# A change to a kernel

A Trainium2 kernel in raw Bass. Each change is traced through the code before it is run; then its result is given, and at the end why.

## The inputs

From the reference program:

~~~python
kernel_name = 'mk_audio_tower_d1_tok_audfeat1024_r4_1b0c00'
~~~

The reference program's inputs, by name, type and shape:

~~~text
x: float32 [16, 375, 256]
L0_tok_W: float32 [256, 768]
L0_tok_b: float32 [256]
L0_attn_Wi: float32 [768, 256]
L0_attn_conv_w: float32 [384, 1, 4]
L0_attn_conv_b: float32 [384]
L0_attn_Wg: float32 [768, 384]
L0_attn_bg: float32 [768]
L0_attn_forget_base: float32 [384]
L0_attn_Wo: float32 [256, 384]
L0_ffn_w1: float32 [1024, 256]
L0_ffn_b1: float32 [1024]
L0_ffn_w2: float32 [256, 1024]
L0_ffn_b2: float32 [256]
~~~

## The kernel

This version passes the check below. Parts that the changes do not touch are left out, as marked.

~~~python
from contextlib import ExitStack
import concourse.bass as bass
from concourse import mybir
ALU = mybir.AluOpType
ACT = mybir.ActivationFunctionType
F32 = mybir.dt.float32
F32R = mybir.dt.float32r
P = 128
NSEQ = 16
T_IN = 375
DIM = 256
SHIFTS = (0, 3, 6)
T = T_IN - SHIFTS[-1]
NH = 3
TP = T + 1
TT = 123
NT = T // TT
KX = DIM // P
HID = 384
KH = HID // P
FF = 1024
KF = FF // P
PART = ((0, 6), (6, 8))
# ... lines 24 to 29 stand in the diff
S_CONVW, S_CONVB, S_BG, S_BASE, S_B1 = 0, 12, 15, 21, 24
S_COLS = 32
WARM_UP, KEEP_WARM = 19, 12
SP_STEPS, SP_TERMS, SP_SPLIT = 20, 9, 2
# ... lines 34 to 36 left out
BANK_T2 = (2, 3)
# ... lines 38 to 40 left out
BANK_T1 = (7, 0)
BANK_T1_FIRST = (5, 6)
BANK_T1_SECOND = (0, 1)
BANK_ALPHA = (2, 3)
BANK_E_NEXT_LAST = (7, 0, 1, 2, 3, 5, 6, 4)
BANK_ATT_LAST = (7, 0, 1)
BANK_T2_LAST = (7, 0)
BANK_E_LAST = (6, 4, 1, 2, 3, 5, 6, 4)
BANK_FFN_LAST = {-2: (2, 3, 5), -1: (7, 0, 1)}
BANK_U = (7, 0, 1)
BANK_GATE = (2, 3, 4)
GATE_ORDER = (2, 0, 1)
BANK_ATT = (5, 6, 4)
BANK_FFN = 2
def need(eng, sem, value):
    if isinstance(value, int) and value <= 0:
        return
    eng.wait_ge(sem, value)
# ... lines 59 to 62 left out
def tok_banks(n):
    return BANK_TOK_SECOND if at(n, 1) else BANK_TOK
def e_banks(n):
    return BANK_E_NEXT_LAST if at(n, NSEQ - 2) else BANK_E_LAST if at(n, NSEQ - 1) else BANK_E
def at(i, k):
    return isinstance(i, int) and i == k
def tower(nc, xT, wtokT, wiT, wgT, woT, w1T, w2T, params, rows, out):
    with ExitStack() as ctx:
        def sb(name, shape, dt=F32):
            return ctx.enter_context(nc.sbuf_tensor(name, shape, dt))
# ... lines 73 to 79 stand in the diff
        w1_sign = sb("w1_sign", [P, KX, FF], F32R)
        w2_sign = sb("w2_sign", [P, KF, DIM], F32R)
        par = sb("par", [P, S_COLS])
        row = sb("row", [P, 2, DIM])
# ... lines 84 to 87 left out
        sp = sb("sp", [P, 6, KH])
        ident = sb("ident", [P, P])
        ones = sb("ones", [P, P])
# ... lines 91 to 103 stand in the diff
        var_eps = [sb(f"var_eps{j}", [P, NT]) for j in (0, 1)]
        rstd = [sb(f"rstd{j}", [P, NT]) for j in (0, 1)]
        xa_h, xa_l = sb("xa_h", [P, KX, TP], F32R), sb("xa_l", [P, KX, TP], F32R)
        xb_h, xb_l = sb("xb_h", [P, KX, TP], F32R), sb("xb_l", [P, KX, TP], F32R)
# ... lines 108 to 123 stand in the diff
        in_wi, in_wg, in_wo = sem("in_wi"), sem("in_wg"), sem("in_wo")
        in_w1, in_w2, in_par, in_row = sem("in_w1"), sem("in_w2"), sem("in_par"), sem("in_row")
        out_stored = [sem("out_stored0"), sem("out_stored1")]
        consts_ready, ident_zero, ident_ready, pads_ready = (
            sem("consts_ready"), sem("ident_zero"), sem("ident_ready"), sem("pads_ready"))
        w_hi, w_lo, wi_lo, wg_lo = sem("w_hi"), sem("w_lo"), sem("wi_lo"), sem("wg_lo")
        sp_step, sp_exp = sem("sp_step"), sem("sp_exp")
        signs_ready = sem("signs_ready")
        folded = sem("folded")
# ... lines 133 to 138 stand in the diff
        veps_ready, rstd_ready = [sem("veps1"), sem("veps2")], [sem("rstd1"), sem("rstd2")]
        xn1_ready, t1_done, xa_hi, xa_lo = sem("xn1_ready"), sem("t1_done"), sem("xa_hi"), sem("xa_lo")
        gi_done = sem("gi_done")
        tap0_ready, taps, u_hi, u_lo = sem("tap0_ready"), sem("taps"), sem("u_hi"), sem("u_lo")
        gate_ready = sem("gate_ready")
        fg_done, tanh_ready = sem("fg_done"), sem("tanh_ready")
        decay_ready, sq_ready, ln_ready, beta_ready = (
            sem("decay_ready"), sem("sq_ready"), sem("ln_ready"), sem("beta_ready"))
        v_ready, xt_ready, scanned, y_ready, y_hi, y_lo = (
            sem("v_ready"), sem("xt_ready"), sem("scanned"), sem("y_ready"), sem("y_hi"), sem("y_lo"))
        att_done, h2_ready = sem("att_done"), sem("h2_ready")
        xn2_ready, t2_done, xb_hi, xb_lo = sem("xn2_ready"), sem("t2_done"), sem("xb_hi"), sem("xb_lo")
        ff1_done, g_ready, g_hi, g_lo = sem("ff1_done"), sem("g_ready"), sem("g_hi"), sem("g_lo")
        ffn_done, ffn_scaled, outb_ready, out_ready = (
            sem("ffn_done"), sem("ffn_scaled"), sem("outb_ready"), sem("out_ready"))
        def raw(a):
            return a.bitcast(F32)
        def steps(body):
            for i in range(NSEQ):
                body(i, i % 2)
        def ffn_tile(n, t):
# ... lines 160 to 165 stand in the diff
            return n + 1 if n < 2 else 2 * n - 1 + (tiles.stop == NT)
        def exists(i):
            return not isinstance(i, int) or 0 <= i < NSEQ
# ... lines 169 to 205 left out
        def _(pool):
# ... lines 207 to 216 left out
            def split_x(n, p):
# ... lines 218 to 223 stand in the diff
                                   ALU.pow).then_inc(rstd_ready[which], 1)
            def residual(n, p):
                if at(n, 0):
                    pool.wait_ge(h2_ready, NT)
# ... lines 228 to 233 stand in the diff
                    ins = pool.tensor_tensor(outb[0:TT, p, t], h[0:TT, n % NH, t], row[0:TT, 1], ALU.add)
                ins.then_inc(outb_ready, 1)
                if at(n, 0):
                    rsqrt(0, 1)
# ... lines 238 to 248 stand in the diff
                    finish(i - 1, 1 - p)
            def finish(n, p):
                pool.wait_ge(outb_ready, n + 1)
                pool.wait_ge(ffn_scaled, n + 1)
                pool.tensor_tensor(outb[0:TT, p], outb[0:TT, p], ffn_s[0:TT], ALU.add).then_inc(out_ready, 1)
            def fold_w2():
                half = KF * DIM // 2
# ... lines 256 to 273 left out
            pool.tensor_tensor(wi_l[:, :, :].rearrange("p a b -> p (a b)"), stage_i,
                               raw(wi_h[:, :, :]).rearrange("p a b -> p (a b)"), ALU.subtract).then_inc(wi_lo, 1)
            rsqrt(0, 0)
# ... lines 277 to 283 stand in the diff
            pool.wait_ge(xn1_ready, 2 * NT)
# ... lines 285 to 289 left out
        def _(act):
# ... lines 291 to 303 left out
                act.activation(staged[:, :], staged[:, :], ACT.Abs).then_inc(abs_ready, 1)
# ... lines 305 to 313 stand in the diff
                hi_part(tok_wh[:, js], tok_raw[:, js], in_tok[k])
            x_part(1, 1)
            hi_part(wi_h[:, :, :].rearrange("p a b -> p (a b)"), stage_i, in_wi)
            hi_part(wg_h[:, :, :].rearrange("p a b -> p (a b)"), stage_c, in_wg)
            signs(w1_sign, stage_a, in_w1)
            def xa_parts(n, banks):
                for c in range(KX):
# ... lines 321 to 327 stand in the diff
                    if c == 0:
                        need(act, v_ready, n - 1)
                        need(act, u_lo, 3 * n)
                    act.activation(uc[:, n % 2, c], ps[:, BANK_U[c], 0:T], ACT.Identity,
                                   scale=par[:, S_CONVW + TAPS * c + 3:S_CONVW + TAPS * c + 4],
                                   bias=par[:, S_CONVB + c:S_CONVB + c + 1]).then_inc(tap0_ready, 1)
            def gate_gelu(n, p, chunks=GATE_ORDER):
                act.wait_ge(gi_done, 6 * n + 2 * KH)
                need(act, y_ready, n - 1)
                for c in chunks:
# ... lines 338 to 343 stand in the diff
            def gates_tanh(n, ms=range(2 * KH)):
                for m in ms:
                    act.wait_ge(fg_done, 6 * n + m + 1)
                    if m == 0:
# ... lines 348 to 353 stand in the diff
            def xb_parts(n, banks=BANK_T2):
                for c in range(KX):
                    act.wait_ge(t2_done, 2 * n + c + 1)
# ... lines 357 to 359 left out
            def decays(n):
                act.preload_act_table_set("natural_log_exp_and_others")
                for c in range(KH):
                    act.wait_ge(tanh_ready, 6 * n + c + 1)
                    act.activation(decay[:, n % 2, c], decay[:, n % 2, c], ACT.Exp, scale=decay_c[:, c:c + 1],
                                   bias=decay_c[:, c:c + 1]).then_inc(decay_ready, 1)
                if at(n, NSEQ - 1):
                    xb_parts(n - 1)
# ... lines 368 to 373 stand in the diff
                               bias=ln_bias[:, 0:1]).then_inc(ln_ready, 1)
                act.wait_ge(ln_ready, n + 1)
                act.activation(beta[:, :, :], beta[:, :, :], ACT.Exp, scale=0.5).then_inc(beta_ready, 1)
            def ffn_gelu(n, half, chunks=None):
                for c in chunks or range(*parts(n)[half]):
# ... lines 379 to 381 left out
                    act.activation(g[:, c], ps[:, e_banks(n)[c], 0:T], ACT.Gelu, scale=alpha1[:, c:c + 1],
                                   bias=par[:, S_B1 + c:S_B1 + c + 1]).then_inc(g_ready, 1)
            def ffn_hi(n, half):
# ... lines 385 to 401 stand in the diff
            magnitudes(1, stage_a)
            last_tap(0)
            u_parts(0)
# ... lines 405 to 407 left out
            def first(i, p):
# ... lines 409 to 420 left out
                decays(0)
# ... lines 422 to 427 stand in the diff
                decays(n)
# ... lines 429 to 441 left out
            def body(i, p):
# ... lines 443 to 461 left out
                gate_gelu(i + 1, 1 - p, GATE_ORDER[:1])
# ... lines 463 to 471 stand in the diff
            for part in range(len(parts(n))):
# ... lines 473 to 476 left out
        def _(dve):
# ... lines 478 to 518 left out
            def add_tok(n, p, tiles=range(NT)):
                for t in tiles:
                    dve.wait_ge(tok_done, 3 * n + t + 1)
                    if t == 0:
                        need(dve, outb_ready, n - NH + 1)
                    dve.tensor_tensor(h[0:TT, n % NH, t], ps[0:TT, tok_banks(n)[t], 0:DIM], row[0:TT, 0],
# ... lines 525 to 530 stand in the diff
                dve.wait_ge(bn_ready[which], 3 * n + tiles.stop)
                dve.tensor_tensor(mo[:, :, 0:2], st[:, :, 1:3], st[:, :, 4:6], ALU.add).then_inc(sums_ready[which], 1)
                dve.tensor_tensor(mo[:, :, 2], st[:, :, 1], st[:, :, 4], ALU.subtract).then_inc(sums_ready[which], 1)
# ... lines 534 to 543 left out
            def norm(n, p, which, xn, ready, transposed, tiles=slice(0, NT)):
                dve.wait_ge(rstd_ready[which], norm_step(n, which, tiles))
                need(dve, transposed, 2 * n)
                for t in range(NT)[tiles]:
                    dve.tensor_scalar(xn[0:TT, t], h[0:TT, n % NH, t], mean[which][0:TT, t:t + 1],
                                      rstd[which][0:TT, t:t + 1], ALU.subtract, ALU.mult).then_inc(ready, 1)
# ... lines 550 to 557 stand in the diff
                        if d == 1:
                            dve.wait_ge(tap0_ready, 3 * n + c + 1)
                        else:
                            dve.wait_ge(taps, 9 * n + 3 * (d - 2) + c + 1)
# ... lines 562 to 598 left out
            def recur(n, chunks=range(KH)):
                dve.wait_ge(xt_ready, n + 1)
                for c in chunks:
                    dve.tensor_tensor_scan(state[:, c], decay[:, n % 2, c], state[:, c], 0.0, ALU.mult,
                                           ALU.add).then_inc(scanned, 1)
            def gated(n, p):
                dve.wait_ge(scanned, 3 * n + 3)
                dve.wait_ge(gate_ready, 3 * n + 3)
# ... lines 607 to 613 stand in the diff
                    dve.wait_ge(g_hi_last, half)
                elif at(n, NSEQ - 1):
                    dve.wait_ge(g_hi, 2 * (n + 1) + (1 if half == 0 else 2))
# ... lines 617 to 619 left out
            def add_att(n, p):
                banks = BANK_ATT_LAST if at(n, NSEQ - 1) else BANK_ATT
# ... lines 622 to 629 left out
            def scale_ffn(n):
                dve.wait_ge(ffn_done, n + 1)
                need(dve, out_ready, n)
                for t in range(NT):
                    ins = dve.tensor_tensor(ffn_s[0:TT, t], ffn_tile(n, t), alpha2[0:TT, :], ALU.mult)
                ins.then_inc(ffn_scaled, 1)
            def wg_low(k):
                dve.wait_ge(w_hi, 4)
                dve.tensor_tensor(wg_l[:, k], stage_c[:, k * 2 * HID:(k + 1) * 2 * HID], raw(wg_h[:, k]),
                                  ALU.subtract).then_inc(wg_lo, 1)
            dve.wait_ge(in_row, 16)
# ... lines 641 to 653 stand in the diff
            def first(i, p):
# ... lines 655 to 666 left out
            def last(i, p):
# ... lines 668 to 686 left out
                def gated_chunk(c):
                    dve.wait_ge(scanned, 3 * n + 1 + c)
                    if c == 0:
                        dve.wait_ge(gate_ready, 3 * n + 3)
# ... lines 691 to 697 stand in the diff
                scale_chunk(1)
# ... lines 699 to 708 left out
                low_chunk(2)
# ... lines 710 to 716 stand in the diff
                if at(i, 0):
                    return first(i, p)
                if at(i, NSEQ - 1):
                    return last(i, p)
                input_term(i)
                if at(i, 1):
# ... lines 723 to 740 stand in the diff
                xa_low(i + 1, BANK_T1)
# ... lines 742 to 745 left out
                conv(i + 1, (1,))
# ... lines 747 to 754 stand in the diff
            p = n % 2
            xb_low(n, BANK_T2_LAST)
# ... lines 757 to 773 left out
        def _(pe):
            def split_product(acc, pairs, first=True, last=True):
                for k, (a, b) in enumerate(pairs):
                    ins = pe.matmul(acc, a, b, start=(first and k == 0), stop=(last and k == len(pairs) - 1))
                return ins
            def busy(bank, n):
                for _ in range(n):
# ... lines 781 to 788 stand in the diff
                pe.wait_ge(x_hi, 1)
# ... lines 790 to 798 left out
                for t in range(NT):
                    for j in range(NJ // 2):
                        add(t, j, (2,))
                pe.wait_ge(w_lo, 2)
                for t in range(NT):
# ... lines 804 to 820 stand in the diff
                    ins.then_inc(tok_done, 1)
            def transposes(n, xn, ready, banks, done):
                for t in range(NT):
                    pe.wait_ge(ready, 3 * n + t + 1)
                    for c in range(KX):
                        ins = pe.transpose(ps[:, banks[c], t * TT:(t + 1) * TT], xn[0:TT, t, c * P:(c + 1) * P],
                                           ident[0:TT, 0:TT])
                        if t == NT - 1:
                            ins.then_inc(done, 1)
# ... lines 830 to 879 left out
            def D(n, prev):
                banks = BANK_ATT_LAST if at(n, NSEQ - 1) else BANK_ATT
                for t in range(NT):
# ... lines 883 to 892 left out
# ... lines 893 to 899 stand in the diff
                    ins.then_inc(att_done, 1)
            def E(n, half):
                for c in range(*parts(n)[half]):
                    if at(n, NSEQ - 2):
                        held = {0: 1, 1: 2, 2: 3, 5: 4, 6: 5, 7: 6}
                        if c in held:
                            pe.wait_ge(tanh_ready, 6 * (n + 1) + held[c])
                    elif c < 3 and exists(n + 1):
                        pe.wait_ge(tanh_ready, 6 * (n + 1) + 4 + c)
# ... lines 909 to 915 stand in the diff
# ... lines 916 to 918 left out
                        ins = split_product(ps[:, e_banks(n)[c], 0:TP], [(w, xb_h[:, k]), (w, xb_l[:, k])],
# ... lines 920 to 948 left out
            def F_last(n, ks):
# ... lines 950 to 958 left out
                for t in range(NT):
                    for k in (2, 3):
                        if t == 0:
                            pe.wait_ge(g_lo, 2 * n + k + 3)
                        ins = split_product(ffn_tile(n, t), ffn_pairs(t, *parts(n)[k]), False, k == 3)
                    ins.then_inc(ffn_done, 1)
            pe.wait_ge(consts_ready, 1)
            busy(BANK_FFN, WARM_UP)
# ... lines 967 to 973 stand in the diff
# ... lines 974 to 976 left out
# ... lines 977 to 983 stand in the diff
                    B(1, -1, range(KH, 2 * KH))
                    return
                if at(i, NSEQ - 1):
# ... lines 987 to 993 stand in the diff
# ... lines 994 to 996 left out
# ... lines 997 to 1003 stand in the diff
                C_forget(i)
                C_input(i)
                if at(i, 1):
# ... lines 1007 to 1009 left out
                    for c in range(KF):
                        ins = pe.matmul(ps[:, BANK_ALPHA[0], 2 * c:2 * c + 2], stage_a[:, c * P:(c + 1) * P],
                                        ones[:, 0:2], start=True, stop=True)
                    ins.then_inc(alpha_sum, 1)
                    pe.matmul(ps[:, BANK_ALPHA[1], 0:DIM], ones[:, :], stage_b[:, 0:DIM], start=True,
                              stop=True).then_inc(alpha_sum, 1)
                    pe.wait_ge(w_lo, 3)
                    A(2, (0,))
# ... lines 1018 to 1030 stand in the diff
                F(i - 1)
# ... lines 1032 to 1039 left out
def kernel(x, L0_tok_W, L0_tok_b, L0_attn_Wi, L0_attn_conv_w, L0_attn_conv_b, L0_attn_Wg, L0_attn_bg,
# ... lines 1041 to 1043 left out
    from concourse.bass_utils import run_bass_kernel_spmd
# ... lines 1045 to 1052 stand in the diff
        "woT": chunked(np.asarray(L0_attn_Wo).T, KH),
        "w1T": chunked(np.asarray(L0_ffn_w1).T, KX),
        "w2T": chunked(np.asarray(L0_ffn_w2).T, KF),
        "params": np.ascontiguousarray(np.concatenate(
            [conv_w, cols(L0_attn_conv_b), cols(L0_attn_bg), cols(L0_attn_forget_base), cols(L0_ffn_b1)], axis=1)),
        "rows": np.ascontiguousarray(np.stack([np.asarray(L0_tok_b), np.asarray(L0_ffn_b2)])),
# ... lines 1059 to 1065 stand in the diff
~~~

## The check

Each version is built for the chip and then run in the instruction-level simulator with its race detector on. The run must end, and the outputs must be finite and agree with the reference within bounds. A version can fail by a data race, a semaphore race, a deadlock, NaN or inf, wrong values, a read of memory that it has not written, or a refusal by the build. The simulator fills memory that was never written with NaN and refuses most reads of bytes that still belong to an earlier tile. The race detector takes semaphore waits and drains, with what follows from them, as order. Queue order serves between TensorE's matmuls and transposes, except in the row-tile case below; on another engine it does not order a compute instruction's write after an earlier compute instruction's read, whatever the distance. It also counts as data races, when nothing orders them, two engines on one PSUM bank and 32-partition quadrant, reads included; two matmuls from different row tiles of one tiling mode into one bank and quadrant; and two Pool instructions in which different Q7 cores both read or both write the same 16 partitions, the cores being counted from each operand's start partition. A wait on an engine's compute instruction covers its earlier compute instructions. Most reads of SBUF or PSUM bytes last written under another tensor's name are refused, padding included.

## Change 1, to the kernel above

~~~diff
--- before.py
+++ after.py
@@ -24,6 +24,10 @@
 LAST_PART = ((0, 2), (2, 4), (4, 6), (6, 8))
 TAPS = 4
 NJ = len(SHIFTS) * KX
+NQ, NR = 41, 3
+X_AT = (0, NR * (NQ + 1), 2 * NR * (NQ + 1))
+DIRECT = 3
+Y_TERMS = (4, 3, 1, 0, 2)
 LN_EPS = 1e-5
 BETA_EPS = 1e-6
 GATE_C = -8.0
@@ -73,7 +77,7 @@
         def sem(name):
             return ctx.enter_context(nc.semaphore(name))
         ps = ctx.enter_context(nc.psum_tensor("ps", [P, 8, 512], F32))
-        tok_wh, tok_wl = sb("tok_wh", [P, NJ, DIM], F32R), sb("tok_wl", [P, NJ, DIM], F32R)
+        gw_h, gw_l = sb("gw_h", [P, 5, KX, DIM], F32R), sb("gw_l", [P, 5, KX, DIM], F32R)
         wi_h, wi_l = sb("wi_h", [P, KX, 2 * HID], F32R), sb("wi_l", [P, KX, 2 * HID], F32R)
         wg_h, wg_l = sb("wg_h", [P, KH, 2 * HID], F32R), sb("wg_l", [P, KH, 2 * HID], F32R)
         wo_h, wo_l = sb("wo_h", [P, KH, DIM], F32R), sb("wo_l", [P, KH, DIM], F32R)
@@ -91,13 +95,16 @@
         mhalf = sb("mhalf", [P, NT])
         ln_bias = sb("ln_bias", [P, 1])
         x_raw = sb("x_raw", [P, 2, KX, T_IN])
-        x_h, x_l = sb("x_h", [P, KX, T_IN], F32R), sb("x_l", [P, KX, T_IN], F32R)
+        v = sb("v", [P, 5, KX, TT])
+        v_h, v_l = sb("v_h", [P, 5, KX, TT], F32R), sb("v_l", [P, 5, KX, TT], F32R)
+        x_h, x_l = (a[:, :, :, :].rearrange("p j k t -> p (j k t)")[:, 0:KX * T_IN].rearrange("p (a b) -> p a b", a=KX)
+                    for a in (v_h, v_l))
         h = sb("h", [P, NH, NT, DIM])
-        sums = sb("sums", [P, 4, NT, DIM])
-        outb, ffn_s, xn2 = sums[:, 0:2], sums[:, 2], sums[:, 3]
+        sums = sb("sums", [P, 3, NT, DIM])
+        outb, ffn_s = sums[:, 0:2], sums[:, 2]
         flat_sums = sums[:, :, :, :].rearrange("p s t d -> p (s t d)")
-        stage_a, stage_o = flat_sums[:, 0:KX * FF], flat_sums[:, 3 * NT * DIM:4 * NT * DIM]
-        xn1 = sb("xn1", [P, NT, DIM])
+        stage_a = flat_sums[:, 0:KX * FF]
+        xn = sb("xn", [P, NT, DIM])
         stats = [sb(f"stats{j}", [P, NT, 6]) for j in (0, 1)]
         moment = [sb(f"moment{j}", [P, NT, 5]) for j in (0, 1)]
         mean = [sb(f"mean{j}", [P, NT]) for j in (0, 1)]
@@ -108,16 +115,26 @@
         uc = sb("uc", [P, 2, KH, T])
         stage_i = uc[:, :, :, :].rearrange("p s a b -> p (s a b)")[:, 0:KX * 2 * HID]
         u_h, u_l = sb("u_h", [P, KH, TP], F32R), sb("u_l", [P, KH, TP], F32R)
-        x1_h, x1_l = (u[:, :, :].rearrange("p a b -> p (a b)")[:, 0:KX * T_IN].rearrange("p (a b) -> p a b", a=KX)
-                      for u in (u_h, u_l))
         gate = sb("gate", [P, 2, KH, T])
         decay = sb("decay", [P, 2, KH, T])
         beta = sb("beta", [P, KH, T])
         state = sb("state", [P, KH, T])
-        y_h, y_l = sb("y_h", [P, KH, T], F32R), sb("y_l", [P, KH, T], F32R)
+        flat_beta, flat_decay, flat_outb = (beta[:, :, :].rearrange("p a b -> p (a b)"),
+                                            decay[:, 0].rearrange("p a b -> p (a b)"),
+                                            sums[:, 1].rearrange("p t d -> p (t d)"))
+        stage_o = flat_beta[:, 0:KH * DIM]
+        tok_r0, tok_r12 = flat_outb[:, 0:KX * DIM], flat_decay[:, 0:2 * KX * DIM]
+        tok_r1, tok_r2 = tok_r12[:, 0:KX * DIM], tok_r12[:, KX * DIM:2 * KX * DIM]
+        tok_sum, tok_mix = flat_beta[:, 0:KX * DIM], flat_beta[:, KX * DIM:2 * KX * DIM]
         g = sb("g", [P, KF, T])
         stage_c, stage_b = (g[:, :, :].rearrange("p a b -> p (a b)")[:, 0:k] for k in (KH * 2 * HID, KF * DIM))
         g_h, g_l = sb("g_h", [P, KF, T], F32R), sb("g_l", [P, KF, T], F32R)
+        flat_gh, flat_gl = (a[:, :, :].rearrange("p a b -> p (a b)") for a in (g_h, g_l))
+        tok_wh, tok_wl = (a[:, 0:NJ * DIM].rearrange("p (j o) -> p j o", j=NJ) for a in (flat_gh, flat_gl))
+        x1_h, x1_l = (a[:, NJ * DIM:NJ * DIM + KX * T_IN].rearrange("p (a b) -> p a b", a=KX)
+                      for a in (flat_gh, flat_gl))
+        y0_h, y0_l = (a[:, NJ * DIM:NJ * DIM + KH * T].rearrange("p (a b) -> p a b", a=KH)
+                      for a in (flat_gh, flat_gl))
         tok_raw = stage_a[:, 0:NJ * DIM].rearrange("p (j o) -> p j o", j=NJ)
         in_x = [sem("in_x0"), sem("in_x1")]
         in_tok = [sem("in_tok0"), sem("in_tok1")]
@@ -133,6 +150,8 @@
         g_hi_last = sem("g_hi_last")
         abs_ready, alpha_sum, alpha_ready = sem("abs_ready"), sem("alpha_sum"), sem("alpha_ready")
         x_hi, x_split = sem("x_hi"), sem("x_split")
+        x_diff, x_terms = sem("x_diff"), sem("x_terms")
+        tok_whole, tok_mixed, gw_hi, gw_lo = sem("tok_whole"), sem("tok_mixed"), sem("gw_hi"), sem("gw_lo")
         tok_done, h_ready = sem("tok_done"), sem("h_ready")
         bn_ready = [sem("bn_ready1"), sem("bn_ready2")]
         sums_ready, terms_ready = [sem("sums1"), sem("sums2")], [sem("terms1"), sem("terms2")]
@@ -160,6 +179,22 @@
             if at(n, NSEQ - 2) or at(n, NSEQ - 1):
                 return ps[0:TT, BANK_FFN_LAST[n - NSEQ][t], 0:DIM]
             return ps[0:TT, BANK_FFN:BANK_FFN + 2].rearrange("p b n -> p (b n)")[:, t * DIM:(t + 1) * DIM]
+        def tok_before(n):
+            return 3 * n if n <= DIRECT else 3 * DIRECT + 5 * (n - DIRECT)
+        def delayed(a, k, d):
+            at0 = X_AT[d % NR] + NR * (d // NR)
+            return a[:, k, at0:at0 + TT]
+        def delays(a, d):
+            at0 = X_AT[d % NR] + NR * (d // NR)
+            return a[:, :, at0:at0 + TT]
+        def by_time(a):
+            return a.rearrange("p (q s r) -> p q s r", s=NT, r=NR)
+        def by_tile(a):
+            return a.rearrange("p (s q r) -> p q s r", s=NT, r=NR)
+        def gated_parts(n):
+            return (y0_h, y0_l) if at(n, 0) else (u_h[:, :, 0:T], u_l[:, :, 0:T])
+        def y_tile(y, k, t):
+            return by_time(y[:, k])[:, :, t]
         def norm_step(n, which, tiles):
             if which == 1:
                 return n + 1
@@ -218,6 +253,28 @@
                 pool.wait_ge(x_hi, n + 1)
                 hi, lo = (x1_h, x1_l) if at(n, 1) else (x_h[:, :, :], x_l[:, :, :])
                 pool.tensor_tensor(lo, x_raw[:, p], raw(hi), ALU.subtract).then_inc(x_split, 1)
+            def x_differences(n, p):
+                pool.wait_ge(in_x[p], 8 * (n - p) + 16)
+                pool.wait_ge(taps, 9 * (n - 1) + 1)
+                x = x_raw[:, p]
+                pool.tensor_tensor(v[:, 1], delays(x, 3), delays(x, 1), ALU.subtract).then_inc(x_diff, 1)
+                pool.tensor_tensor(v[:, 2], delays(x, 4), delays(x, 2), ALU.subtract).then_inc(x_diff, 1)
+                pool.tensor_tensor(v[:, 0], delays(x, 2), delays(x, 0), ALU.subtract).then_inc(x_diff, 1)
+                pool.tensor_tensor(v[:, 3], delays(x, 2), delays(x, 1), ALU.subtract).then_inc(x_diff, 1)
+                pool.tensor_tensor(v[:, 4], delays(x, 3), delays(x, 2), ALU.subtract).then_inc(x_diff, 1)
+            def terms_low(n):
+                pool.wait_ge(x_hi, n + 1)
+                pool.tensor_tensor(v_l[:, :, :, :].rearrange("p j k t -> p (j k t)"),
+                                   v[:, :, :, :].rearrange("p j k t -> p (j k t)"),
+                                   raw(v_h[:, :, :, :]).rearrange("p j k t -> p (j k t)"),
+                                   ALU.subtract).then_inc(x_split, 1)
+            def tok_sums():
+                pool.wait_ge(alpha_sum, 2)
+                pool.wait_ge(scanned, 3)
+                pool.tensor_tensor(tok_r0, raw(flat_gh[:, 0:KX * DIM]), raw(flat_gl[:, 0:KX * DIM]),
+                                   ALU.add).then_inc(tok_whole, 1)
+                pool.tensor_tensor(tok_r12, raw(flat_gh[:, KX * DIM:3 * KX * DIM]),
+                                   raw(flat_gl[:, KX * DIM:3 * KX * DIM]), ALU.add).then_inc(tok_whole, 1)
             def rsqrt(n, which, tiles=slice(0, NT)):
                 pool.wait_ge(veps_ready[which], norm_step(n, which, tiles))
                 pool.tensor_tensor(rstd[which][0:TT, tiles], var_eps[which][0:TT, tiles], mhalf[0:TT, tiles],
@@ -228,6 +285,8 @@
                 else:
                     rsqrt(n, 1)
                     pool.wait_ge(xn2_ready, 3 * n + NT)
+                    if DIRECT <= n + 2 < NSEQ:
+                        terms_low(n + 2)
                 if not at(n, 0) and not at(n, 1):
                     pool.wait_ge(out_stored[p], 8 * (n - p))
                 for t in range(NT):
@@ -238,11 +297,14 @@
             def body(i, p):
                 if at(i, 1):
                     residual(0, 0)
+                    tok_sums()
                 if exists(i + 1) and not at(i, 0):
                     rsqrt(i + 1, 0, slice(0, 2))
                     rsqrt(i + 1, 0, slice(2, NT))
-                if exists(i + 2):
-                    split_x(i + 2, p)
+                if at(i, 0):
+                    split_x(2, p)
+                elif exists(i + 2):
+                    x_differences(i + 2, p)
                 if not at(i, 0):
                     residual(i, p)
                 if exists(i - 1):
@@ -277,7 +339,6 @@
             pool.wait_ge(xn1_ready, NT)
             wg_low(1)
             wg_low(2)
-            pool.wait_ge(tok_done, 6)
             for padded in (u_h, u_l):
                 pool.memset(raw(padded[:, :, T:TP]), 0.0).then_inc(pads_ready, 1)
             rsqrt(1, 0)
@@ -305,9 +366,25 @@
             def x_part(n, p):
                 act.wait_ge(in_x[p], 8 * (n - p) + 16)
                 if not at(n, 1):
-                    need(act, tok_done, 3 * n)
+                    need(act, tok_done, tok_before(n))
                 dst = x1_h if at(n, 1) else x_h[:, :, :]
                 act.activation(dst, x_raw[:, p], ACT.Copy).then_inc(x_hi, 1)
+            def terms_high(n):
+                act.wait_ge(x_terms, 3 * (n - DIRECT) + 3)
+                act.wait_ge(tok_done, tok_before(n))
+                act.activation(v_h[:, :, :, :].rearrange("p j k t -> p (j k t)"),
+                               v[:, :, :, :].rearrange("p j k t -> p (j k t)"), ACT.Copy).then_inc(x_hi, 1)
+            def outer_weights():
+                for j, (src, scale) in ((0, (0, 0.5)), (2, (2, 1.0))):
+                    cols = slice(src * KX * DIM, (src + 1) * KX * DIM)
+                    for dst, whole in ((gw_h, flat_gh), (gw_l, flat_gl)):
+                        act.activation(dst[:, j].rearrange("p k d -> p (k d)"), raw(whole[:, cols]), ACT.Copy,
+                                       scale=scale).then_inc(gw_hi, 1)
+            def inner_weights():
+                for k, (j, src, scale) in enumerate(((4, tok_sum, -0.5), (3, tok_r1, -1.0 / 6), (1, tok_mix, 1.0 / 6))):
+                    act.wait_ge(tok_mixed, (3, 5, 5)[k])
+                    act.activation(gw_h[:, j].rearrange("p k d -> p (k d)"), src, ACT.Copy,
+                                   scale=scale).then_inc(gw_hi, 1)
             x_part(0, 0)
             for k in (0, 1):
                 js = slice(k * NJ // 2, (k + 1) * NJ // 2)
@@ -321,7 +398,7 @@
                     act.wait_ge(t1_done, 2 * n + c + 1)
                     if c == 0:
                         need(act, gi_done, 6 * n)
-                    act.activation(xa_h[:, c, 0:T], ps[:, banks[c], 0:T], ACT.Copy).then_inc(xa_hi, 1)
+                    act.activation(by_time(xa_h[:, c, 0:T]), by_tile(ps[:, banks[c], 0:T]), ACT.Copy).then_inc(xa_hi, 1)
             def last_tap(n, chunks=range(KH)):
                 for c in chunks:
                     act.wait_ge(gi_done, 6 * n + c + 1)
@@ -338,6 +415,7 @@
                     act.activation(gate[:, p, c], ps[:, BANK_GATE[c], 0:T], ACT.Gelu).then_inc(gate_ready, 1)
             def u_parts(n, chunks=range(KH)):
                 need(act, fg_done, 6 * n)
+                need(act, att_done, 3 * n if n > 1 else 0)
                 for c in chunks:
                     act.wait_ge(taps, 9 * n + 3 * (c + 1) if at(n, 0) or at(n, 1) else 9 * n + 6 + c + 1)
                     act.activation(u_h[:, c, 0:T], uc[:, n % 2, c], ACT.Copy).then_inc(u_hi, 1)
@@ -348,6 +426,8 @@
                         need(act, scanned, 3 * (n - 1))
                     if m == KH:
                         need(act, y_lo, n)
+                    if at(n, 2) and m == 0:
+                        act.wait_ge(gw_lo, 3)
                     dst = decay[:, n % 2, m] if m < KH else state[:, m - KH]
                     act.activation(dst, ps[:, fg_banks(n)[m], 0:T], ACT.Tanh, scale=0.5,
                                    bias=half_bg[:, m:m + 1]).then_inc(tanh_ready, 1)
@@ -368,6 +448,8 @@
                 else:
                     act.wait_ge(decay_ready, 3 * n + 3)
                     need(act, xt_ready, n)
+                    if at(n, 0):
+                        act.wait_ge(w_lo, 3)
                     act.activation(beta[:, :, :], decay[:, n % 2], ACT.Square).then_inc(sq_ready, 1)
                 act.wait_ge(sq_ready, n + 1)
                 act.activation(beta[:, :, :], beta[:, :, :], ACT.Ln, scale=-0.25,
@@ -385,17 +467,19 @@
                 a, b = parts(n)[half]
                 act.wait_ge(g_ready, 8 * n + b)
                 need(act, ffn_done, n)
+                if at(n, 0) and half == 0:
+                    act.wait_ge(tok_whole, 2)
                 act.activation(g_h[:, a:b], g[:, a:b],
                                ACT.Copy).then_inc(g_hi, 1)
             def y_part_chunk(n, c):
                 act.wait_ge(y_ready, n + 1 + c)
                 if c == 0:
                     act.wait_ge(att_done, 3 * n)
-                act.activation(y_h[:, c], state[:, c], ACT.Copy).then_inc(y_hi, 1)
+                act.activation(u_h[:, c, 0:T], state[:, c], ACT.Copy).then_inc(y_hi, 1)
             def y_part(n):
                 act.wait_ge(y_ready, n + 1)
                 need(act, att_done, 3 * n)
-                act.activation(y_h[:, :, :], state[:, :, :], ACT.Copy).then_inc(y_hi, 1)
+                act.activation(gated_parts(n)[0], state[:, :, :], ACT.Copy).then_inc(y_hi, 1)
             act.wait_ge(in_par, 16)
             xa_parts(0, BANK_T1_FIRST)
             act.preload_act_table_set("gelu_and_others")
@@ -422,6 +506,7 @@
                 gate_gelu(1, 1, GATE_ORDER[1:])
                 gates_tanh(1, range(KH))
                 y_part(0)
+                outer_weights()
             def last(i, p):
                 n = NSEQ - 1
                 gates_tanh(n, range(KH))
@@ -463,9 +548,11 @@
                 last_tap(i + 1)
                 gate_gelu(i + 1, 1 - p, GATE_ORDER[1:])
                 ffn_hi(i - 1, 1)
+                u_parts(i + 1)
+                if at(i, 1):
+                    inner_weights()
                 if exists(i + 2):
-                    x_part(i + 2, p)
-                u_parts(i + 1)
+                    terms_high(i + 2)
             steps(body)
             n = NSEQ - 1
             xb_parts(n, BANK_T2_LAST)
@@ -525,6 +612,65 @@
                                       ALU.add).then_inc(h_ready, 1)
                     dve.wait_ge(h_ready, 3 * n + t + 1)
                     dve.bn_stats(stats[0][0:TT, t], h[0:TT, n % NH, t]).then_inc(bn_ready[0], 1)
+            def tok_outputs(n, stage):
+                hn, pst = h[0:TT, n % NH], [ps[0:TT, b] for b in tok_banks(n)]
+                done, had = tok_before(n), 3 * DIRECT + 8 * (n - DIRECT)
+                m1, m2, m3 = pst[0][:, 0:DIM], pst[0][:, DIM:2 * DIM], pst[1][:, 0:DIM]
+                m0, m4 = pst[2][:, 0:DIM], pst[2][:, DIM:2 * DIM]
+                def out(k, t, ins):
+                    ins.then_inc(h_ready, 1)
+                    dve.wait_ge(h_ready, had + k)
+                    if t is not None:
+                        dve.bn_stats(stats[0][0:TT, t], hn[:, t]).then_inc(bn_ready[0], 1)
+                if stage == 0:
+                    dve.wait_ge(tok_done, done + 1)
+                    need(dve, outb_ready, n - NH + 1)
+                    out(1, None, dve.tensor_tensor(hn[:, 0], m1, row[0:TT, 0], ALU.add))
+                    dve.wait_ge(tok_done, done + 2)
+                    dve.tensor_tensor(hn[:, 1], hn[:, 0], m2, ALU.subtract).then_inc(h_ready, 1)
+                    dve.tensor_tensor(hn[:, 2], hn[:, 0], m2, ALU.add).then_inc(h_ready, 1)
+                    dve.wait_ge(tok_done, done + 3)
+                    dve.wait_ge(h_ready, had + 3)
+                    out(4, 1, dve.scalar_tensor_tensor(out=hn[:, 1], in0=m3, scalar=2.0, in1=hn[:, 1],
+                                                       op0=ALU.mult, op1=ALU.add))
+                    dve.wait_ge(tok_done, done + 4)
+                    out(5, None, dve.tensor_tensor(hn[:, 0], m0, hn[:, 2], ALU.add))
+                    out(6, 0, dve.tensor_tensor(hn[:, 0], m3, hn[:, 0], ALU.add))
+                else:
+                    dve.wait_ge(tok_done, done + 5)
+                    out(7, None, dve.tensor_tensor(hn[:, 2], m4, hn[:, 2], ALU.add))
+                    out(8, 2, dve.scalar_tensor_tensor(out=hn[:, 2], in0=m3, scalar=4.0, in1=hn[:, 2],
+                                                       op0=ALU.mult, op1=ALU.add))
+            def x_combine(n, p):
+                k = n - DIRECT
+                dve.wait_ge(x_diff, 5 * k + 5)
+                dve.scalar_tensor_tensor(out=v[:, 0:3:2], in0=v[:, 0:2], scalar=-2.0, in1=v[:, 1:3],
+                                         op0=ALU.mult, op1=ALU.add).then_inc(x_terms, 1)
+                dve.scalar_tensor_tensor(out=v[:, 3], in0=v[:, 3], scalar=-2.0, in1=v[:, 4],
+                                         op0=ALU.mult, op1=ALU.add).then_inc(x_terms, 1)
+                dve.wait_ge(x_terms, 3 * k + 2)
+                dve.scalar_tensor_tensor(out=v[:, 4], in0=delays(x_raw[:, p], 1), scalar=-2.0, in1=v[:, 4],
+                                         op0=ALU.mult, op1=ALU.add).then_inc(x_terms, 1)
+            def mix_weights():
+                dve.wait_ge(tok_whole, 2)
+                dve.wait_ge(xt_ready, 2)
+                dve.tensor_tensor(tok_sum, tok_r0, tok_r2, ALU.add).then_inc(tok_mixed, 1)
+                dve.scalar_tensor_tensor(out=tok_mix, in0=tok_r1, scalar=2.0, in1=tok_r0,
+                                         op0=ALU.mult, op1=ALU.add).then_inc(tok_mixed, 1)
+                dve.wait_ge(tok_mixed, 1)
+                dve.tensor_tensor(tok_sum, tok_sum, tok_r1, ALU.add).then_inc(tok_mixed, 1)
+                dve.wait_ge(tok_mixed, 2)
+                dve.scalar_tensor_tensor(out=tok_mix, in0=tok_r2, scalar=4.0, in1=tok_mix,
+                                         op0=ALU.mult, op1=ALU.add).then_inc(tok_mixed, 1)
+                dve.wait_ge(tok_mixed, 3)
+                dve.scalar_tensor_tensor(out=tok_r1, in0=tok_r1, scalar=-2.0, in1=tok_sum,
+                                         op0=ALU.mult, op1=ALU.add).then_inc(tok_mixed, 1)
+            def mixed_low():
+                for k, (j, src, scale) in enumerate(((4, tok_sum, -0.5), (3, tok_r1, -1.0 / 6), (1, tok_mix, 1.0 / 6))):
+                    dve.wait_ge(gw_hi, 4 + k + 1)
+                    dve.scalar_tensor_tensor(out=gw_l[:, j].rearrange("p k d -> p (k d)"), in0=src, scalar=scale,
+                                             in1=raw(gw_h[:, j]).rearrange("p k d -> p (k d)"),
+                                             op0=ALU.mult, op1=ALU.subtract).then_inc(gw_lo, 1)
             def moments(n, which, tiles=slice(0, NT)):
                 st, mo = stats[which][0:TT, tiles], moment[which][0:TT, tiles]
                 k = norm_step(n, which, tiles)
@@ -550,8 +696,8 @@
             def xa_low(n, banks):
                 for c in range(KX):
                     dve.wait_ge(xa_hi, 2 * n + c + 1)
-                    dve.tensor_tensor(xa_l[:, c, 0:T], ps[:, banks[c], 0:T], raw(xa_h[:, c, 0:T]),
-                                      ALU.subtract).then_inc(xa_lo, 1)
+                    dve.tensor_tensor(by_time(xa_l[:, c, 0:T]), by_tile(ps[:, banks[c], 0:T]),
+                                      by_time(raw(xa_h[:, c, 0:T])), ALU.subtract).then_inc(xa_lo, 1)
             def conv(n, delays):
                 for d in delays:
                     for c in range(KH):
@@ -607,7 +753,8 @@
                 dve.tensor_tensor(state[:, :, :], state[:, :, :], gate[:, p], ALU.mult).then_inc(y_ready, 1)
             def y_low(n):
                 dve.wait_ge(y_hi, n + 1)
-                dve.tensor_tensor(y_l[:, :, :], state[:, :, :], raw(y_h[:, :, :]), ALU.subtract).then_inc(y_lo, 1)
+                yh, yl = gated_parts(n)
+                dve.tensor_tensor(yl, state[:, :, :], raw(yh), ALU.subtract).then_inc(y_lo, 1)
             def ffn_low(n, half):
                 a, b = parts(n)[half]
                 if at(n, NSEQ - 1) and half in (1, 2):
@@ -641,13 +788,13 @@
             add_tok(0, 0)
             moments(0, 0)
             wg_low(0)
-            norm(0, 0, 0, xn1, xn1_ready, t1_done)
+            norm(0, 0, 0, xn, xn1_ready, t1_done)
             add_tok(1, 1, (0, 1))
             xa_low(0, BANK_T1_FIRST)
             add_tok(1, 1, (2,))
             moments(1, 0)
             conv_by_chunk(0)
-            norm(1, 1, 0, xn1, xn1_ready, t1_done)
+            norm(1, 1, 0, xn, xn1_ready, t1_done)
             softplus_end()
             xa_low(1, BANK_T1_SECOND)
             lo_part(5, flat(wo_l), stage_o, flat(wo_h))
@@ -691,7 +838,7 @@
                     dve.tensor_tensor(state[:, c], state[:, c], gate[:, p, c], ALU.mult).then_inc(y_ready, 1)
                 def low_chunk(c):
                     dve.wait_ge(y_hi, n + 1 + c)
-                    dve.tensor_tensor(y_l[:, c], state[:, c], raw(y_h[:, c]), ALU.subtract).then_inc(y_lo, 1)
+                    dve.tensor_tensor(u_l[:, c, 0:T], state[:, c], raw(u_h[:, c, 0:T]), ALU.subtract).then_inc(y_lo, 1)
                 input_chunk(0)
                 input_chunk(1)
                 scale_chunk(0)
@@ -710,7 +857,7 @@
                 ffn_low(n - 1, 0)
                 add_att(n, p)
                 ffn_low(n - 1, 1)
-                norm(n, p, 1, xn2, xn2_ready, t2_done)
+                norm(n, p, 1, xn, xn2_ready, t2_done)
                 ffn_low(n - 1, 2)
                 ffn_low(n - 1, 3)
             def body(i, p):
@@ -723,18 +870,18 @@
                     add_tok(2, 0, (0,))
                     add_att(0, 0)
                     add_tok(2, 0, (1,))
-                    norm(0, 0, 1, xn2, xn2_ready, t2_done)
+                    norm(0, 0, 1, xn, xn2_ready, t2_done)
                     moments(2, 0, slice(0, 2))
                     add_tok(2, 0, (2,))
                     xb_low(0)
                 else:
                     xb_low(i - 1)
-                    add_tok(i + 1, 1 - p, (0, 1))
+                    tok_outputs(i + 1, 0)
                     moments(i + 1, 0, slice(0, 2))
-                    add_tok(i + 1, 1 - p, (2,))
+                    tok_outputs(i + 1, 1)
                 moments(i + 1, 0, slice(2, NT))
-                norm(i + 1, 1 - p, 0, xn1, xn1_ready, t1_done, slice(0, 2))
-                norm(i + 1, 1 - p, 0, xn1, xn1_ready, t1_done, slice(2, NT))
+                norm(i + 1, 1 - p, 0, xn, xn1_ready, t1_done, slice(0, 2))
+                norm(i + 1, 1 - p, 0, xn, xn1_ready, t1_done, slice(2, NT))
                 scale_input(i, 0, 2)
                 scale_input(i, 2, 3)
                 recur(i, range(0, 1))
@@ -747,8 +894,14 @@
                 ffn_low(i - 1, 1)
                 conv(i + 1, (2, 3))
                 u_low(i + 1)
+                if at(i, 1):
+                    mix_weights()
+                if exists(i + 2):
+                    x_combine(i + 2, p)
                 add_att(i, p)
-                norm(i, p, 1, xn2, xn2_ready, t2_done)
+                if at(i, 1):
+                    mixed_low()
+                norm(i, p, 1, xn, xn2_ready, t2_done)
                 scale_ffn(i - 1)
             steps(body)
             n = NSEQ - 1
@@ -781,8 +934,7 @@
                     pe.matmul(ps[:, bank, 0:P], ones[:, :], ones[:, :], start=True, stop=True)
             def A_first():
                 def add(t, j, which):
-                    f0 = t * TT + SHIFTS[j // KX]
-                    xh, xl = (x[:, j % KX, f0:f0 + TT] for x in (x_h, x_l))
+                    xh, xl = (delayed(x, j % KX, t + j // KX) for x in (x_h, x_l))
                     pairs = [(xh, tok_wh[:, j]), (xh, tok_wl[:, j]), (xl, tok_wh[:, j])]
                     return split_product(ps[0:TT, BANK_TOK[t], 0:DIM], [pairs[w] for w in which],
                                          j == 0 and 0 in which, j == NJ - 1 and 2 in which)
@@ -804,17 +956,30 @@
                     for j in range(NJ // 2, NJ):
                         ins = add(t, j, (0, 1, 2))
                     ins.then_inc(tok_done, 1)
+            def A_terms(n):
+                if n == DIRECT:
+                    pe.wait_ge(gw_lo, 3)
+                for m, j in enumerate(Y_TERMS):
+                    bank, half = tok_banks(n)[(0, 0, 1, 2, 2)[m]], (0, 1, 0, 0, 1)[m]
+                    if half == 0:
+                        pe.wait_ge(tanh_ready, 6 * (n - 1) + (1, 1, 2, 3)[m])
+                    for k in range(KX):
+                        vh, vl, gh, gl = v_h[:, j, k], v_l[:, j, k], gw_h[:, j, k], gw_l[:, j, k]
+                        ins = split_product(ps[0:TT, bank, half * DIM:(half + 1) * DIM],
+                                            [(vh, gh), (vh, gl), (vl, gh)], k == 0, k == KX - 1)
+                    ins.then_inc(tok_done, 1)
             def A(n, tiles=range(NT)):
                 if at(n, 0):
                     return A_first()
                 pe.wait_ge(x_split, n + 1)
+                if n >= DIRECT:
+                    return A_terms(n)
                 xs = (x1_h, x1_l) if at(n, 1) else (x_h, x_l)
                 for t in tiles:
                     if not at(n, 1):
                         need(pe, tanh_ready, 6 * (n - 1) + t + (3 if at(n, 2) else 1))
                     for j in range(NJ):
-                        f0 = t * TT + SHIFTS[j // KX]
-                        xh, xl = (x[:, j % KX, f0:f0 + TT] for x in xs)
+                        xh, xl = (delayed(x, j % KX, t + j // KX) for x in xs)
                         ins = split_product(ps[0:TT, tok_banks(n)[t], 0:DIM],
                                             [(xh, tok_wh[:, j]), (xh, tok_wl[:, j]), (xl, tok_wh[:, j])],
                                             j == 0, j == NJ - 1)
@@ -893,7 +1058,7 @@
                     for k in range(KH):
                         if t == 0 and (k == 0 or at(n, NSEQ - 1)):
                             pe.wait_ge(y_lo, n + 1 + k)
-                        yh, yl = (y[:, k, t * TT:(t + 1) * TT] for y in (y_h, y_l))
+                        yh, yl = (y_tile(y, k, t) for y in gated_parts(n))
                         ins = split_product(ps[0:TT, banks[t], 0:DIM],
                                             [(yh, wo_h[:, k]), (yh, wo_l[:, k]), (yl, wo_h[:, k])],
                                             k == 0, k == KH - 1)
@@ -909,7 +1074,7 @@
                     if at(n, NSEQ - 1) and c == 3:
                         pe.wait_ge(ffn_scaled, n)
                     if c == 5 and exists(n + 2):
-                        pe.wait_ge(h_ready, 3 * (n + 2) + 3)
+                        pe.wait_ge(h_ready, 9 if at(n, 0) else 3 * DIRECT + 8 * (n + 3 - DIRECT))
                     if c >= 6 and not at(n, NSEQ - 2):
                         pe.wait_ge(g_ready, 8 * n + c - 5)
                     for k in range(KX):
@@ -967,7 +1132,7 @@
             A(0)
             A(1, (0, 1))
             pe.wait_ge(ident_ready, 1)
-            transposes(0, xn1, xn1_ready, BANK_T1_FIRST, t1_done)
+            transposes(0, xn, xn1_ready, BANK_T1_FIRST, t1_done)
             A(1, (2,))
             pe.wait_ge(wi_lo, 1)
             pe.wait_ge(pads_ready, 4)
@@ -977,7 +1142,7 @@
             def body(i, p):
                 if at(i, 0):
                     C_forget(0)
-                    transposes(1, xn1, xn1_ready, BANK_T1_SECOND, t1_done)
+                    transposes(1, xn, xn1_ready, BANK_T1_SECOND, t1_done)
                     C_input(0, [KH])
                     B(1, -1, range(KH))
                     C_input(0, [KH + 1, KH + 2])
@@ -987,7 +1152,7 @@
                     C_forget(i)
                     C_input(i, [KH])
                     pe.wait_ge(ffn_scaled, i - 1)
-                    transposes(i - 1, xn2, xn2_ready, BANK_T2, t2_done)
+                    transposes(i - 1, xn, xn2_ready, BANK_T2, t2_done)
                     C_input(i, [KH + 1, KH + 2])
                     for part in range(len(parts(i - 1))):
                         E(i - 1, part)
@@ -997,7 +1162,7 @@
                     F_low(i - 1, 0)
                     F_high(i - 1, 2)
                     F_high(i - 1, 3)
-                    transposes(i, xn2, xn2_ready, BANK_T2_LAST, t2_done)
+                    transposes(i, xn, xn2_ready, BANK_T2_LAST, t2_done)
                     for k in (1, 2, 3):
                         F_low(i - 1, k)
                     return
@@ -1018,13 +1183,13 @@
                     D(0, -1)
                     A(2, (1, 2))
                     pe.wait_ge(alpha_ready, 2)
-                    transposes(0, xn2, xn2_ready, BANK_T2, t2_done)
+                    transposes(0, xn, xn2_ready, BANK_T2, t2_done)
                 else:
                     pe.wait_ge(ffn_scaled, i - 1)
-                    transposes(i - 1, xn2, xn2_ready, BANK_T2, t2_done)
+                    transposes(i - 1, xn, xn2_ready, BANK_T2, t2_done)
                     A(i + 1)
                 E(i - 1, 0)
-                transposes(i + 1, xn1, xn1_ready, BANK_T1, t1_done)
+                transposes(i + 1, xn, xn1_ready, BANK_T1, t1_done)
                 E(i - 1, 1)
                 B(i + 1, i - 1)
                 D(i, i - 1)
@@ -1045,8 +1210,9 @@
     def cols(v):
         return np.asarray(v).reshape(-1, P).T
     conv_w = np.asarray(L0_attn_conv_w).reshape(KH, P, TAPS).transpose(1, 0, 2).reshape(P, KH * TAPS)
+    order = [t for k in range(NT) for t in range(T_IN) if t // NR % NT == k]
     arrays = {
-        "xT": np.ascontiguousarray(np.asarray(x).reshape(NSEQ, T_IN, KX, P).transpose(0, 3, 2, 1)),
+        "xT": np.ascontiguousarray(np.asarray(x).reshape(NSEQ, T_IN, KX, P).transpose(0, 3, 2, 1)[..., order]),
         "wtokT": chunked(np.asarray(L0_tok_W).T, NJ),
         "wiT": chunked(np.asarray(L0_attn_Wi).T, KX),
         "wgT": chunked(np.asarray(L0_attn_Wg).T, KH),
@@ -1059,7 +1225,8 @@
     }
     nc = bacc.Bacc("TRN2", target_bir_lowering=False, num_devices=1)
     args = [nc.dram_tensor(name, a.shape, F32, kind="ExternalInput").ap() for name, a in arrays.items()]
-    out = nc.dram_tensor("out", (NSEQ, T, DIM), F32, kind="ExternalOutput").ap()
-    tower(nc, *args, out.rearrange("s (t p) d -> s p t d", p=TT))
+    out = nc.dram_tensor("out", (NSEQ, TT, NT, DIM), F32, kind="ExternalOutput").ap()
+    tower(nc, *args, out)
     r = run_bass_kernel_spmd(nc, [arrays], core_ids=[0])
-    return r.results[0]["out"]
+    rows_first = np.asarray(r.results[0]["out"]).reshape(NSEQ, NQ, NR, NT, DIM)
+    return np.ascontiguousarray(rows_first.transpose(0, 1, 3, 2, 4)).reshape(NSEQ, T, DIM)
~~~

### Trace

1. The hunks in order:
- Constants NQ=41, NR=3, X_AT, DIRECT=3, Y_TERMS.
- `gw_h/gw_l` replace `tok_wh/tok_wl` as tensors.
- `v`, `v_h`, `v_l` added; `x_h/x_l` become views of `v_h/v_l`; `sums` shrinks to 3 slots; one `xn` replaces `xn1` and `xn2`.
- `y_h/y_l` removed (y goes to `u_h/u_l`, image 0 to views of `g_h/g_l`); token weights, x1 and weight staging become views of `g_h`, `g_l`, `beta`, `decay` and `sums`.
- New semaphores x_diff, x_terms, tok_whole, tok_mixed, gw_hi, gw_lo; helpers for delays and time order.
- Pool: `x_differences`, `terms_low`, `tok_sums`. ACT: `terms_high`, `outer_weights`, `inner_weights`, extra waits. DVE: `tok_outputs`, `x_combine`, `mix_weights`, `mixed_low`.
- PE: `A_terms`, `delayed`, `y_tile`, new `h_ready` count in E. Host: permuted xT and output.

2. Input layout. T_IN=375 gives 125 groups of 3. Classes by group%3 hold 42, 42 and 41 groups: 126, 126 and 123 columns. X_AT = (0, 126, 252). `delayed` d=3 reads 3..126, d=4 reads 129..252, d=2 reads 252..375. All are in bounds and match t = 9q+3d+r. Output rows are (q, r) within tile s, and the host transpose yields (q, s, r), which is time order.

3. Arithmetic of the five terms. Do the transforms agree? v0 = -2(x2-x0)+(x3-x1) = 2x0-x1-2x2+x3. v2 = -2(x3-x1)+(x4-x2). v3 = 2x1-3x2+x3. v4 = -2x1-x2+x3. v1 = x3-x1. The weights are 0.5r0, r2, -0.5(r0+r1+r2), -(r0-r1+r2)/6 and (r0+2r1+4r2)/6. This is the five-point scheme at 0, 1, -1, 2 and infinity. The outputs are y0=m0+m1+m2+m3, y1=m1-m2+2m3 and y2=m1+m2+4m3+m4; `tok_outputs` forms exactly these. Values close.

4. Space. Known tensors in bytes per partition: gw 20480, wi 12288, wg 18432, wo 6144, signs 16384, par/row/sp/ident/ones 3272, x_raw 6000, v family 14760, h 9216, sums 9216, xn 3072, xa/xb 11840, uc 8856, u 8880, gate 8856, decay 8856, beta and state 8856, g 11808, g_h/g_l 23616. These total 210832. Statistics and small vectors are about 352. The left-out declarations probably hold a 1024-byte `alpha2` and about 70 bytes more, giving near 212280 against the Trainium skill's SBUF figure of about 208 KiB (212992). This is tight, but the printed lines do not exceed it.

5. View bounds. x1 ends at 1536+750=2286 and y0 at 1536+1107=2643, both within 2952. x_h takes 750 of 1230. stage_a takes 2048 of 2304. stage_o takes 768 of 1107. All fit, and views share their tensor's name.

6. Shared `xn`. Can norm(i+1) overwrite rows that transposes(i-1) still reads? In the middle body DVE runs `xb_low(i - 1)` first, behind xb_hi, behind t2_done of image i-1. Before norm(i, ..., xn2_ready), `conv(i + 1, ...)` has followed B(i+1), which PE issues after transposes(i+1). Closed for the middle trips; `first` and parts of `last` are left out.

7. Counts. Images 0 to 2 give 3 tok_done and 3 h_ready each, 9 in all. Image 3 starts at tok_before=9 and had=9. It adds 5 tok_done (one per m) and 8 h_ready (out 1, two plain increments, outs 4 to 8). E(n) at c=5 waits 9+8n; n=1 gives 17, the end of image 3. Agreement; no deadlock arises from this count.

8. `v` reuse on Pool. terms_low(n-1) reads v and x_differences(n) writes it on the same engine. The writer waits `taps, 9*(n-1)+1`; taps of image n-1 follow its transposes, its norm and A(n-1), which waited `x_split`. Ordered.

9. In-place steps in `tok_outputs`. hn[:,0] is rewritten after `wait_ge(h_ready, had + 4)`, which covers both earlier reads. hn[:,2] is rewritten by out(7) after had+6. SBUF order closes.

10. PSUM use by `A_terms`. `bank, half = tok_banks(n)[(0, 0, 1, 2, 2)[m]], (0, 1, 0, 0, 1)[m]`: m=0 writes columns 0..255 of tok_banks[0], m=1 columns 256..511 of the same bank, m=2 bank [1], and m=3 and m=4 the two halves of bank [2]. Each m ends with `ins.then_inc(tok_done, 1)`. The only inner wait, on tanh_ready, is under `if half == 0`, so m=1 and m=4 start with no wait. Each group finishes before the next in its bank starts, so the cleared written-bits do no harm to the sums.

11. Does DVE read a bank while PE still writes its other half? For n=3 (body i=2), DVE does `dve.wait_ge(tok_done, done + 1)` with done=9, so value 10, which is m=0 only. It then reads m1 = `pst[0][:, 0:DIM]`. PE goes straight on to the six matmuls of m=1 into `pst[0]` columns 256..511, partitions 0 to 122. Same bank and same quadrants, different engines.

12. Could another wait order that pair? Before this read DVE has waited on xb_hi (behind transposes(i-1), which PE issues before A(i+1)), on outb_ready n-2 (Pool's residual of an earlier image), and on tok_done 10. None follows m=1. In the other direction PE does not wait on h_ready between m=0 and m=1. The pair is unordered. The Trainium skill's PSUM page says disjoint columns of one bank and quadrant still collide, and asks for guarding by bank and quadrant.

13. The same shape recurs at bank [2]: `dve.wait_ge(tok_done, done + 4)` precedes the m0 read (out 5), while PE writes m=4 into the other half and signals done+5 only afterwards. Bank [1] holds m3 alone and is clean. The replaced `add_tok` used one bank per tile with one increment per finished tile, so it had no such overlap. BANK_TOK's numbers are left out, but both halves use the same list element, so the values do not matter.

14. Other places, briefly. `mix_weights` waits tok_whole 2 and a beta reader through xt_ready, and each chained step waits tok_mixed. `inner_weights` waits 3, 5, 5. `mixed_low` waits gw_hi 5, 6, 7 after four outer increments. `A_terms` at n=3 waits gw_lo 3. These close.

15. Ranking. The m1 read beside the m=1 matmuls is unordered in every image from 3 to 15, and the m0 read beside m=4 likewise. Arithmetic, counts and bounds otherwise hold; space is tight but not shown to overflow. The forecast is a PSUM bank conflict between TensorE and VectorE, first in image 3.

Verdict before the run: it fails with a data race (chance of passing: 5 in 100).

### Result

The version was refused by the build.

~~~text
AssertionError: matmul: the stationary operand (lhsT) lowers to [[2952, 128], [9, 41], [1, 3]], which must be a [K, M] pattern with exactly one free dimension (got 3 dims including the partition dim); slice or rearrange lhsT so its free dims merge (the compiler back end: "RHS AP can only have one free dimension")
  line 177, in steps: body(i, i % 2)
  line 1183, in body: D(0, -1)
  line 1062, in D: ins = split_product(ps[0:TT, banks[t], 0:DIM],
  line 930, in split_product: ins = pe.matmul(acc, a, b, start=(first and k == 0), stop=(last and k == len(pairs) - 1))
~~~

## Trying a fix

The message rejects the stationary operand in `D(0, -1)`: partition pair `[2952, 128]`, then free pairs `[9, 41]` and `[1, 3]`. The change's `y_tile` takes `by_time(y[:, k])[:, :, t]`: 41 groups of 3 columns, one every 9. Those pairs cannot merge, while a matmul takes one free dimension there. `state` is in time order, but output tiles are strided classes. A repair must give each tile its 123 columns in one free dimension; 123 adjacent columns do. Storing y high and low parts by tile does so, the inverse of the reordering of `xa_h` and `xa_l`; the matmul cannot gather these groups through its stationary operand. `y_part`, `y_low` and their last-image chunk forms need it, as all feed `D`. Separately, steps 11 to 13 found VectorE reading one half-bank while TensorE fills the other; the patch makes the reads wait for both halves.

~~~diff
--- before.py
+++ after.py
@@ -195,5 +195,5 @@
             return (y0_h, y0_l) if at(n, 0) else (u_h[:, :, 0:T], u_l[:, :, 0:T])
         def y_tile(y, k, t):
-            return by_time(y[:, k])[:, :, t]
+            return y[:, k, t * TT:(t + 1) * TT]
         def norm_step(n, which, tiles):
             if which == 1:
@@ -476,9 +476,12 @@
                 if c == 0:
                     act.wait_ge(att_done, 3 * n)
-                act.activation(u_h[:, c, 0:T], state[:, c], ACT.Copy).then_inc(y_hi, 1)
+                act.activation(by_tile(u_h[:, c, 0:T]), by_time(state[:, c]), ACT.Copy).then_inc(y_hi, 1)
             def y_part(n):
                 act.wait_ge(y_ready, n + 1)
                 need(act, att_done, 3 * n)
-                act.activation(gated_parts(n)[0], state[:, :, :], ACT.Copy).then_inc(y_hi, 1)
+                yh = gated_parts(n)[0]
+                for c in range(KH):
+                    ins = act.activation(by_tile(yh[:, c]), by_time(state[:, c]), ACT.Copy)
+                ins.then_inc(y_hi, 1)
             act.wait_ge(in_par, 16)
             xa_parts(0, BANK_T1_FIRST)
@@ -624,5 +627,5 @@
                         dve.bn_stats(stats[0][0:TT, t], hn[:, t]).then_inc(bn_ready[0], 1)
                 if stage == 0:
-                    dve.wait_ge(tok_done, done + 1)
+                    dve.wait_ge(tok_done, done + 2)
                     need(dve, outb_ready, n - NH + 1)
                     out(1, None, dve.tensor_tensor(hn[:, 0], m1, row[0:TT, 0], ALU.add))
@@ -634,5 +637,5 @@
                     out(4, 1, dve.scalar_tensor_tensor(out=hn[:, 1], in0=m3, scalar=2.0, in1=hn[:, 1],
                                                        op0=ALU.mult, op1=ALU.add))
-                    dve.wait_ge(tok_done, done + 4)
+                    dve.wait_ge(tok_done, done + 5)
                     out(5, None, dve.tensor_tensor(hn[:, 0], m0, hn[:, 2], ALU.add))
                     out(6, 0, dve.tensor_tensor(hn[:, 0], m3, hn[:, 0], ALU.add))
@@ -755,5 +758,8 @@
                 dve.wait_ge(y_hi, n + 1)
                 yh, yl = gated_parts(n)
-                dve.tensor_tensor(yl, state[:, :, :], raw(yh), ALU.subtract).then_inc(y_lo, 1)
+                for c in range(KH):
+                    ins = dve.tensor_tensor(by_tile(yl[:, c]), by_time(state[:, c]), by_tile(raw(yh[:, c])),
+                                            ALU.subtract)
+                ins.then_inc(y_lo, 1)
             def ffn_low(n, half):
                 a, b = parts(n)[half]
@@ -839,5 +845,6 @@
                 def low_chunk(c):
                     dve.wait_ge(y_hi, n + 1 + c)
-                    dve.tensor_tensor(u_l[:, c, 0:T], state[:, c], raw(u_h[:, c, 0:T]), ALU.subtract).then_inc(y_lo, 1)
+                    dve.tensor_tensor(by_tile(u_l[:, c, 0:T]), by_time(state[:, c]),
+                                      by_tile(raw(u_h[:, c, 0:T])), ALU.subtract).then_inc(y_lo, 1)
                 input_chunk(0)
                 input_chunk(1)
~~~

Each y operand becomes 123 adjacent columns, and both parts use the same order. The per-chunk loops increment `y_hi` and `y_lo` once per image, so the counts stand; three free dimensions match `xa_low`, which was built before `D`. The later `tok_done` waits separate the half-banks, and no printed wait of TensorE between the halves depends on those reads, so they should add no deadlock. Left-out waits around shared `xn`, `beta` and `decay`, and the tight space, remain the main risks. Chance of passing: 76 in 100.

The patched version passed the check.

The run confirms that the tile-ordered y parts pass the build and the simulation; the patched version was not run on a chip. It cures the build fault for the check. Both `tok_done` edits passed only together with it, so no run shows the bank conflict or proves them alone. They give up reading `m1` or `m0` beside the other half's matmuls, and leave the later waits for `done + 2` and `done + 5` redundant.

## Why change 1 failed

A matmul's stationary operand may have one free dimension beside the partition dimension; here the rule comes from the build's assertion. Two free pairs merge only when the outer step equals the inner step times the inner count, which would be 3, not 9. Before the change, `y[:, k, t * TT:(t + 1) * TT]` kept the operand one run of 123 columns.

On a chip. The build refuses this version, so no program exists and nothing reaches a chip.

The trace in hindsight. No step tested `return by_time(y[:, k])[:, :, t]`. Step 1 summed up the helpers as time order, and step 5 checked that the views stay within their tensors, not the shape of what reaches `pe.matmul`. The printed code settled it: `split_product` passes `yh` and `yl` as the stationary argument. The other changed stationary slices, `delayed` and `v_h[:, j, k]`, are contiguous runs of 123.

Steps 11 to 13 found an unordered pair: DVE reads `m1` after `done + 1` while PE may write the other half of the bank. By the PSUM page's bank and quadrant rule it is a likely second fault, but it was never run alone, and the patched version waits for both halves. Step 15 erred in ranking it first, since a build refusal precedes any simulation.

To carry over. When a layout change makes a matmul's stationary operand a strided view, write out its step and count pairs: after merging, exactly one free dimension may remain beside the partition dimension. Test this before any ordering question, because the build checks it first.
